# A change to a kernel

A Trainium2 kernel in raw Bass. Each change is traced through the code before it is run; then its result is given, and at the end why.

## The inputs

The reference program's inputs, by name, type and shape:

~~~text
L0_attn_x: float32 [4, 1024, 128]
L0_attn_Wq: float32 [1024, 128]
L0_attn_Wk: float32 [256, 128]
L0_attn_Wv: float32 [256, 128]
L0_attn_Wo: float32 [128, 1024]
L0_ffn_Wg: float32 [128, 8]
L0_ffn_W1: float32 [8, 128, 512]
L0_ffn_b1: float32 [8, 512]
L0_ffn_W2: float32 [8, 512, 128]
L0_ffn_b2: float32 [8, 128]
L0_c: float32 [4, 128]
L0_wmod: float32 [128, 768]
~~~

## The kernel

This version passes the check below. Parts that the changes do not touch are left out, as marked.

~~~python
from contextlib import ExitStack
import numpy as np
import concourse.bass as bass
from concourse import mybir
F32 = mybir.dt.float32
F32R = mybir.dt.float32r
BF16 = mybir.dt.bfloat16
I32 = mybir.dt.int32
U32 = mybir.dt.uint32
ALU = mybir.AluOpType
ACT = mybir.ActivationFunctionType
P = 128
BATCHES = 4
SEQ = 1024
HEADS, KV, D = 16, 4, 64
REP = HEADS // KV
SOFTCAP = 30.0
SCORE_SCALE = 1.0 / (D ** 0.5 * SOFTCAP)
EPS = 1e-5
EXPERTS, FF = 8, 512
FC = FF // P
TOKENS = BATCHES * SEQ
TILES = TOKENS // P
BATCH_TILES = SEQ // P
BLOCKS = TILES // 2
BT = 2 * P
CAP = TOKENS // EXPERTS
ST = CAP // P
HALF = P // 2
B = 32
HALVES = (slice(0, HALF), slice(HALF, P))
ROW_H, ROW_G, ROW_X, ROW_ID, ROW = 0, P, 2 * P, 3 * P, 400
# ... lines 33 to 41 stand in the diff
    ("k",): 4,
    ("logits", 0): 4, ("logits", 1): 2,
# ... lines 44 to 46 left out
    ("v",): 1,
    ("wo",): 1,
# ... lines 49 to 56 stand in the diff
    return t - (t + BATCH_TILES - 1) // BATCH_TILES
def mixes(t):
# ... lines 59 to 61 left out
def build(nc, x, wq, wk, wv, wo, wg, w1, b1, w2, b2, c, wmod, out):
# ... lines 63 to 65 left out
    with ctx:
# ... lines 67 to 72 left out
        def sems(*names):
            return [sem(n) for n in names]
        x_sb = sb("x_sb", [P, TILES, P])
        Q = sb("Q", [P, Q_RING, 2 * REP, BT])
        K = sb("K", [P, K_RING, 2, BT])
        V = sb("V", [P, V_RING, KV * D])
        VD = sb("VD", [P, VD_RING, KV * D])
        VM = sb("VM", [P, VM_RING, KV * D])
        PR = sb("PR", [P, P_RING, 2 * REP * P])
        PM = sb("PM", [P, P_RING, 2 * REP * P])
        O = sb("O", [P, 2, 2, REP * P])
        OH = sb("OH", [P, 2, 2, REP * P], F32R)
        OL = sb("OL", [P, 2, 2, REP * P], F32R)
# ... lines 86 to 88 left out
        R = sb("R", [P, REP * P])
# ... lines 90 to 95 left out
        WoH, WoL = sb("WoH", [P, 2 * REP, P], F32R), sb("WoL", [P, 2 * REP, P], F32R)
# ... lines 97 to 106 left out
        mod = sb("mod", [P, BATCHES, 3, P])
# ... lines 108 to 110 left out
        XN = sb("XN", [P, BT])
        XH, XL = sb("XH", [P, 2, BT], F32R), sb("XL", [P, 2, BT], F32R)
        stats1, mv1 = sb("stats1", [P, 2, 6]), sb("mv1", [P, TILES, 2])
        stats2, mv2 = sb("stats2", [P, 6]), sb("mv2", [P, TILES, 2])
        var1, rstd1, minus1, shift1 = sb("var1", [P, TILES]), sb("rstd1", [P, TILES]), sb("minus1", [P, TILES]), sb("shift1", [P, TILES])
        var2, rstd2 = sb("var2", [P, TILES]), sb("rstd2", [P, TILES])
        PAY = sb("PAY", [P, PAY_RING, ROW])
        h2T = sb("h2T", [P, P])
        logits, e8 = sb("logits", [P, TILES, 8]), sb("e8", [P, 8])
# ... lines 120 to 127 left out
        ident = sb("ident", [P, P])
        before = sb("before", [P, P])
        earlier = YT[:, 0:P]
# ... lines 131 to 133 left out
        neg_half = sb("neg_half", [P, 2])
# ... lines 135 to 137 left out
        rows = []
# ... lines 139 to 144 left out
        w2_sb = [at.rearrange("p (c n) -> p c n", n=P) for at in w2_at]
        w1_sb = w_stage[:, :].rearrange("p (e f) -> p e f", e=EXPERTS)
        hidden = [PM[:, 2 * n:2 * n + 2, :].rearrange("p a (b s) -> p (a b) s", s=CAP) for n in range(2)]
        xTH, xTL = xT[:, 0, :, :], xT[:, 1, :, :]
        w1H, w1L = (w[:, :].rearrange("p (n f) -> p n f", n=2) for w in (WqH, WqL))
        b2_row = V[:, 0:4, :].rearrange("p a (b n) -> p (a b) n", n=P)
        done_rows = [at[:, :].rearrange("p (s d) -> p s d", s=ST) for at in (sumsT, R)]
        own = pb("own", [P, 2, REP * P])
        turns = pb("turns", [P, 6, 512])
# ... lines 154 to 156 left out
        mod_out, empty_in, row_rest_in = sems("mod_out", "empty_in", "row_rest_in")
        pay_out = [sem(f"pay_out{n}") for n in range(PAY_RING)]
        x1_out = [sem(f"x1_out{n}") for n in range(PAY_RING)]
        rows_in = [sem(f"rows_in{n}") for n in range(EXPERTS)]
        w2_in = [sem(f"w2_in{n}") for n in range(EXPERTS)]
        mixed_in = [sem(f"mixed_in{n}") for n in range(VM_RING)]
        final_out = [sem(f"final_out{n}") for n in range(2)]
        consts, banks_cleared, c_exped, c_plus, c_inverted, silu_done, columns_done, rows_done, mod_kept, sa_kept, ca_kept = sems(
            "consts", "banks_cleared", "c_exped", "c_plus", "c_inverted", "silu_done", "columns_done", "rows_done", "mod_kept", "sa_kept", "ca_kept")
        cb_kept, sign_done, size_done, gate_half, gates_kept, weights_h, weights_l = sems(
            "cb_kept", "sign_done", "size_done", "gate_half", "gates_kept", "weights_h", "weights_l")
        ga_signed, ga_kept, ga_sized, ga_half, ga_done = sems("ga_signed", "ga_kept", "ga_sized", "ga_half", "ga_done")
        stats1_done, mv1_done, var1_done, rstd1_done, minus1_done, shift1_done, normed1, x_turned, xh_done, xf_done, xl_done = sems(
            "stats1_done", "mv1_done", "var1_done", "rstd1_done", "minus1_done", "shift1_done", "normed1", "x_turned", "xh_done", "xf_done", "xl_done")
        k_projected, k_kept, v_projected, v_kept, vd_done = sems("k_projected", "k_kept", "v_projected", "v_kept", "vd_done")
        q_projected = [sem(f"q_projected{g}") for g in range(KV)]
        q_kept = [sem(f"q_kept{n}") for n in range(KV)]
        scored, merged, tanhed, exped, masked, pv_done, summed = sems(
            "scored", "merged", "tanhed", "exped", "masked", "pv_done", "summed")
        sums_turned, inverted, spread_done, scaled, oh_done, ol_done = sems(
            "sums_turned", "inverted", "spread_done", "scaled", "oh_done", "ol_done")
        wo_done, yT_kept, y_turned, x1_done, stats2_done, mv2_done, var2_done, rstd2_done = sems(
            "wo_done", "yT_kept", "y_turned", "x1_done", "stats2_done", "mv2_done", "var2_done", "rstd2_done")
        n_done, m_done, h2_done, h2_turned, h2_kept, logits_done, l_kept, top_done, at_done, neg_done = sems(
            "n_done", "m_done", "h2_done", "h2_turned", "h2_kept", "logits_done", "l_kept", "top_done", "at_done", "neg_done")
        one_done, seen_done, e_done, gate_done, g_done, placed, slot_done, slot_i_done, id_done = sems(
            "one_done", "seen_done", "e_done", "gate_done", "g_done", "placed", "slot_done", "slot_i_done", "id_done")
# ... lines 184 to 189 stand in the diff
        stage_m = w_stage[:, (HEADS + 2 * KV) * D:(HEADS + 2 * KV) * D + 6 * P]
        stage_o = w_stage[:, EXPERTS * FF - HEADS * D:EXPERTS * FF].rearrange("p (i n) -> p i n", n=P)
        QH = HEADS * D // 2
        split = (
            (WkH[:, :], WkL[:, :], stage_k), (WqH[:, :QH], WqL[:, :QH], stage_q[:, :QH]), (WvH[:, :], WvL[:, :], stage_v),
            (WqH[:, QH:], WqL[:, QH:], stage_q[:, QH:]),
            (WoH[:, REP:, :], WoL[:, REP:, :], stage_o[:, REP:, :]), (WoH[:, :REP, :], WoL[:, :REP, :], stage_o[:, :REP, :]))
        SPLIT_K, SPLIT_Q0, SPLIT_V, SPLIT_Q1, SPLIT_O1, SPLIT_O0 = range(6)
        split_in = (wk_in, wq_in, wv_in, wq_in, wo_in, wo_in)
        CONSTS = 14
# ... lines 200 to 205 stand in the diff
            sorted_v = sorted_rows.rearrange("(e n p) r -> e p n r", e=EXPERTS, p=P)[:, :, 0:ST, :]
            sp.dma_start(x_sb[:, 0:BATCH_TILES, :], x_v[0]).then_inc(x_in[0], 16)
# ... lines 208 to 218 left out
            for e in range(EXPERTS):
                sp.dma_start(sorted_v[e], empty_row.unsqueeze(1).to_broadcast([P, ST, ROW])).then_inc(empty_in, 16)
# ... lines 221 to 224 left out
            sp.dma_start(mod[:, :, :, :].rearrange("p b j n -> p (b j n)"),
                         mod_dram.rearrange("b n -> (b n)").unsqueeze(0).to_broadcast([P, BATCHES * 3 * P])).then_inc(mod_in, 16)
# ... lines 227 to 238 left out
            def store_x(t):
                r = t % PAY_RING
                sp.wait_ge(x1_done, t + 1)
                sp.dma_start(out[t * P:(t + 1) * P, :], PAY[:, r, ROW_X:ROW_X + P]).then_inc(x1_out[r], 16)
            for e in range(-24, TILES - 14, 2):
# ... lines 244 to 251 left out
            sp.wait_ge(pv_done, TILES)
            sp.dma_start(b2_row, b2.unsqueeze(0).to_broadcast([P, EXPERTS, P])).then_inc(b2_in, 16)
            sp.wait_ge(empty_in, 16 * EXPERTS)
            sp.wait_ge(scored, 2 * TILES)
            for r in range(PAY_RING):
                sp.wait_ge(pay_out[r], 16 * (TILES // PAY_RING))
            for e in range(EXPERTS):
                if e == 0:
                    sp.dma_start(rows[e][:, :, 0:P], sorted_v[e][:, :, 0:P]).then_inc(rows_in[e], 16)
                    sp.dma_start(rows[e][:, :, P:ROW], sorted_v[e][:, :, P:ROW]).then_inc(row_rest_in, 16)
                    sp.wait_ge(oh_done, 2 * TILES)
                    sp.wait_ge(ol_done, 2 * TILES)
                    sp.wait_ge(summed, TILES)
                else:
                    sp.dma_start(rows[e], sorted_v[e]).then_inc(rows_in[e], 16)
                sp.dma_start(w2_sb[e], w2[e].rearrange("(c p) n -> p c n", p=P)).then_inc(w2_in[e], 16)
            for n in range(2):
                sp.wait_ge(final_out[n], 16 * ST * EXPERTS // 2)
# ... lines 270 to 276 stand in the diff
                return n, bank[use]
            def take_two(*use):
                n = HOME[use[0], use[1] % 2, *use[2:]]
# ... lines 280 to 282 left out
                bank[use] = turns[:, n:n + 2, :]
                return n, bank[use]
            def three_passes(dst, wh, wl, xh, xl):
                pe.matmul(dst, wh, xh, start=True, stop=False)
                pe.matmul(dst, wh, xl, start=False, stop=False)
                return pe.matmul(dst, wl, xh, start=False, stop=True)
            def turn_x(k):
                n, ps = take("x", k)
                pe.wait_ge(normed1, 2 * k + 2)
                for j in range(2):
                    last = pe.transpose(ps[:, j * P:(j + 1) * P], XN[:, j * P:(j + 1) * P], ident[:, :])
                last.then_inc(x_turned, 1)
                freed[n] = xl_done, k + 1
            def project_k(k):
                n, ps = take("k", k)
# ... lines 298 to 300 left out
                for c_ in range(2):
                    w = slice(c_ * P, (c_ + 1) * P)
                    last = three_passes(ps[:, c_ * BT:(c_ + 1) * BT], WkH[:, w], WkL[:, w], XH[:, k % 2, :], XL[:, k % 2, :])
                last.then_inc(k_projected, 1)
                freed[n] = k_kept, k + 1
            def project_v(k):
                n, ps = take("v", k)
# ... lines 308 to 310 left out
                for j in range(2):
                    tok, dst = slice(j * P, (j + 1) * P), ps[:, j * BT:(j + 1) * BT]
                    pe.matmul(dst, XH[:, k % 2, tok], WvH[:, :], start=True, stop=False)
                    pe.matmul(dst, XL[:, k % 2, tok], WvH[:, :], start=False, stop=False)
                    last = pe.matmul(dst, XH[:, k % 2, tok], WvL[:, :], start=False, stop=True)
                last.then_inc(v_projected, 1)
                freed[n] = v_kept, k + 1
            def project_q(k, g):
                n, ps = take("q", k, g)
# ... lines 320 to 322 left out
                for a in range(2):
                    w = slice((2 * g + a) * P, (2 * g + a + 1) * P)
                    last = three_passes(ps[:, a * BT:(a + 1) * BT], WqH[:, w], WqL[:, w], XH[:, k % 2, :], XL[:, k % 2, :])
                last.then_inc(q_projected[g], 1)
                freed[n] = q_kept[g], k + 1
            def score(t, h):
# ... lines 329 to 340 left out
                if first(t):
                    for half in range(2):
                        for a in range(2):
                            last = pe.matmul(own[HALVES[half], a, :].rearrange("p (r n) -> p r n", n=P),
# ... lines 345 to 347 left out
                n, ps = take_two("before", t, h)
# ... lines 349 to 352 left out
                for lo in range(P - B, -1, -B):
                    for a in range(2):
                        last = pe.matmul(ps[lo:lo + B, a, :].rearrange("p (r n) -> p r n", n=P)[:, :, 0:lo + B],
# ... lines 356 to 359 left out
            def attend(t):
                n, ps = take_two("pv", t)
# ... lines 362 to 373 left out
                for x in range(2):
                    for c in range(2):
                        v = V[:, t % V_RING, :] if first(t) else VM[:, t % VM_RING, :] if c else V[:, (t - 1) % V_RING, :]
                        for g in range(KV):
                            d = slice(g * D + 32 * x, g * D + 32 * x + 32)
                            last = pe.matmul(out_of(c, x, g), v[:, d], probabilities(PM if first(t) else PR, slice(0, P), g, c),
                                             start=(x == 0), stop=(x == 1 and first(t)), tile_position=(0, 32 * g))
                if not first(t):
                    for x in range(2):
                        for g in range(KV):
                            d = slice(g * D + 32 * x, g * D + 32 * x + 32)
                            for c in range(2):
                                last = pe.matmul(out_of(c, x, g), VD[HALVES[c], t % VD_RING, d], probabilities(PM, HALVES[c], g, c),
                                                 start=False, stop=(x == 1), tile_position=(HALF * c, 32 * g))
                last.then_inc(pv_done, 1)
                freed[n] = scaled, 2 * t + 1
                freed[n + 1] = scaled, 2 * t + 2
            def sums(t):
                n, ps = take("sums", t)
# ... lines 393 to 396 left out
                for g in range(KV):
                    p = (PM if first(t) else PR)[:, (2 * t + g // 2) % P_RING, :]
                    last = pe.matmul(ps[32 * g:32 * g + 32, :], ones32[:, :], p[:, (g % 2) * REP * P:(g % 2 + 1) * REP * P],
                                     start=True, stop=True, tile_position=(0, 32 * g))
                last.then_inc(summed, 1)
                freed[n] = sums_turned, t + 1
            def out_project(k):
# ... lines 404 to 416 stand in the diff
                n, ps = take("y", t)
                pe.wait_ge(yT_kept, t // 2 + 1)
                pe.transpose(ps[:, 0:P], YT[:, t % 2 * P:(t % 2 + 1) * P], ident[:, :]).then_inc(y_turned, 1)
                freed[n] = h2_done, t + 1
            def turn_h2(t):
                n, ps = take("h2", t)
                pe.wait_ge(h2_done, t + 1)
                pe.transpose(ps[:, 0:P], PAY[:, t % PAY_RING, ROW_H:ROW_H + P], ident[:, :]).then_inc(h2_turned, 1)
                freed[n] = h2_kept, t + 1
            def score_experts(t):
                n, ps = take("logits", t)
                pe.wait_ge(h2_kept, t + 1)
                pe.matmul(ps[:, 0:EXPERTS], h2T[:, :], Wg[:, :], start=True, stop=True).then_inc(logits_done, 1)
                freed[n] = l_kept, t + 1
            def count(t):
                n, ps = take("count", t)
                pe.wait_ge(one_done, t + 1)
                if t:
                    pe.wait_ge(seen_done, t)
                pe.matmul(ps[:, 0:EXPERTS], earlier_b[:, :], onehot[:, t, :], start=True, stop=False)
                pe.matmul(ps[:, 0:EXPERTS], ones_b[:, :], seen[:, t, :], start=False, stop=True).then_inc(placed, 1)
                freed[n] = slot_done, t + 1
            n, ps = take("columns")
# ... lines 440 to 442 left out
            for j in range(3):
                last = pe.matmul(ps[:, 4 * j:4 * j + BATCHES], stage_m[:, j * P:(j + 1) * P], siluT[:, :], start=True, stop=True)
            last.then_inc(columns_done, 1)
            freed[n] = ga_sized, 1
            n, ps = take("rows")
            pe.matmul(ps[0:BATCHES, 0:3 * P], siluT[:, :], stage_m[:, 3 * P:6 * P], start=True, stop=True).then_inc(rows_done, 1)
# ... lines 449 to 465 stand in the diff
                if is_tile(e + 14):
                    attend(e + 14)
                if is_tile(e + 16):
                    project_v(e // 2 + 8)
# ... lines 470 to 484 stand in the diff
                if is_tile(e + 18):
                    project_k(e // 2 + 9)
# ... lines 487 to 489 left out
                    attend(e + 15)
                if is_tile(e + 20):
# ... lines 492 to 499 stand in the diff
            def turn_rows(e):
                pe.wait_ge(rows_in[e], 16)
                if e >= 2:
                    pe.wait_ge(xTL_kept, e - 1)
                for s in range(ST):
                    last = pe.transpose(turn_banks[e % 2][:, s * P:(s + 1) * P], rows[e][:, s, ROW_H:ROW_H + P], ident[:, :])
                last.then_inc(rows_turned, 1)
            def up(e):
                pe.wait_ge(xTL_kept, e + 1)
                pe.wait_ge(w1L_kept, e + 1)
                for f in range(FC):
                    w = slice(f * P, (f + 1) * P)
                    if e:
                        pe.wait_ge(relu_done, FC * (e - 1) + f + 1)
                    three_passes(up_banks[f], w1H[:, e % 2, w], w1L[:, e % 2, w], xTH[:, e % 2, :],
                                 xTL[:, e % 2, :]).then_inc(up_done, 1)
            def down(e):
                pe.wait_ge(relu_done, FC * (e + 1))
                pe.wait_ge(w2_in[e], 16)
                for pair in range(2):
                    if e:
                        pe.wait_ge(b2_added, 2 * (e - 1) + pair + 1)
                    for s in (2 * pair, 2 * pair + 1):
                        for f in range(FC):
# ... lines 524 to 529 stand in the diff
            for e in range(1, EXPERTS - 1):
                up(e)
                turn_rows(e + 1)
# ... lines 533 to 539 stand in the diff
                act.activation(split[i][0], split[i][2], ACT.Copy).then_inc(weights_h, 1)
            def normalise1(t):
# ... lines 542 to 547 left out
            def high_x(k):
# ... lines 549 to 557 left out
                act.activation(XH[:, k % 2, :], bank["x", k][:, 0:BT], ACT.Identity, bias=sa_col[:, b:b + 1],
# ... lines 559 to 607 left out
            def keep_h2(t):
                act.wait_ge(h2_turned, t + 1)
                if t:
                    act.wait_ge(logits_done, t)
                act.activation(h2T[:, :], bank["h2", t][:, 0:P], ACT.Copy).then_inc(h2_kept, 1)
            def gate_row(t):
                act.wait_ge(gate_done, t + 1)
                if t == 0:
                    act.wait_ge(mod_in, 16)
                    act.wait_ge(empty_in, 16 * EXPERTS)
                if t >= PAY_RING:
                    act.wait_ge(pay_out[t % PAY_RING], 16 * (t // PAY_RING))
                act.activation(PAY[:, t % PAY_RING, ROW_G:ROW_G + P], mod[:, t // BATCH_TILES, 2, :], ACT.Copy,
                               scale=gate[:, t:t + 1]).then_inc(g_done, 1)
            def exp_gate(t):
                act.wait_ge(neg_done, t + 1)
                if t:
                    act.wait_ge(e_done, t)
                act.activation(e8[:, :], logits[:, t, :], ACT.Exp, bias=neg_top[:, t:t + 1],
                               accum_out=e_sum[:, t:t + 1]).then_inc(e_done, 1)
# ... lines 628 to 634 left out
            act.activation(mod3_flat, bank["rows",][0:BATCHES, 0:3 * P], ACT.Copy).then_inc(mod_kept, 1)
            for e in range(-18, TILES - 4, 2):
                if is_tile(e + 10):
# ... lines 638 to 644 stand in the diff
                if is_tile(e + 12):
                    keep_q(e // 2 + 6, 1)
# ... lines 647 to 653 left out
                    keep_q(e // 2 + 6, 3)
                if is_tile(e + 9):
# ... lines 656 to 669 stand in the diff
                if is_tile(e + 16):
# ... lines 671 to 673 left out
                if is_tile(e + 12):
# ... lines 675 to 696 stand in the diff
                act.activation(w1H[:, e % 2, :], w1_sb[:, e, :], ACT.Copy).then_inc(w1H_kept, 1)
            def high_rows(e):
                act.wait_ge(rows_turned, e + 1)
                if e >= 2:
                    act.wait_ge(up_done, FC * (e - 1))
                act.activation(xTH[:, e % 2, :], turn_banks[e % 2], ACT.Copy).then_inc(xTH_kept, 1)
            def relu(e):
                if e >= 2:
                    act.wait_ge(down_done, 2 * (e - 1))
                for f in range(FC):
                    act.wait_ge(up_done, FC * e + f + 1)
                    act.activation(hidden[e % 2][:, f, :], up_banks[f], ACT.Relu, bias=b1_col[:, e, f:f + 1]).then_inc(relu_done, 1)
            act.wait_ge(w1_in, 16)
            act.wait_ge(rest_in, 32)
            act.wait_ge(masked, 2 * TILES)
# ... lines 712 to 721 left out
        def program_dve(dve):
# ... lines 723 to 773 left out
            def add_x(t):
                r = t % PAY_RING
                dve.wait_ge(y_turned, t + 1)
                if t >= PAY_RING:
                    dve.wait_ge(pay_out[r], 16 * (t // PAY_RING))
                    dve.wait_ge(x1_out[r], 16 * (t // PAY_RING))
                elif t == 0:
                    dve.wait_ge(empty_in, 16 * EXPERTS)
                dve.tensor_tensor(PAY[:, r, ROW_X:ROW_X + P], bank["y", t][:, 0:P], x_sb[:, t, :], ALU.add).then_inc(x1_done, 1)
            def measure2(t):
                dve.wait_ge(x1_done, t + 1)
                if t:
                    dve.wait_ge(mv2_done, t)
                dve.bn_stats(stats2[:, :], PAY[:, t % PAY_RING, ROW_X:ROW_X + P]).then_inc(stats2_done, 1)
            def gather2(t):
                dve.wait_ge(stats2_done, t + 1)
                dve.bn_aggr(mv2[:, t, :], stats2[:, :]).then_inc(mv2_done, 1)
            def normalise2(t):
                dve.wait_ge(rstd2_done, t + 1)
                dve.tensor_scalar(bank["y", t][:, P:2 * P], PAY[:, t % PAY_RING, ROW_X:ROW_X + P], mv2[:, t, 0:1], rstd2[:, t:t + 1],
                                  ALU.subtract, ALU.mult).then_inc(n_done, 1)
            def modulate2(t):
                n = bank["y", t][:, P:2 * P]
                dve.wait_ge(n_done, t + 1)
                if t == 0:
                    dve.wait_ge(mod_in, 16)
                dve.tensor_tensor(n, n, mod[:, t // BATCH_TILES, 1, :], ALU.mult).then_inc(m_done, 1)
            def shift2(t):
                dve.wait_ge(m_done, t + 1)
                dve.tensor_tensor(PAY[:, t % PAY_RING, ROW_H:ROW_H + P], bank["y", t][:, P:2 * P], mod[:, t // BATCH_TILES, 0, :],
                                  ALU.add).then_inc(h2_done, 1)
            def keep_logits(t):
                dve.wait_ge(logits_done, t + 1)
                dve.tensor_copy(logits[:, t, :], bank["logits", t][:, 0:EXPERTS]).then_inc(l_kept, 1)
            def top8(t):
                dve.wait_ge(l_kept, t + 1)
                dve.max(top[:, t, :], logits[:, t, :]).then_inc(top_done, 1)
            def which(t):
                dve.wait_ge(top_done, t + 1)
                dve.max_index(top_at[:, t, :], top[:, t, :], logits[:, t, :]).then_inc(at_done, 1)
            def negate(t):
                dve.wait_ge(top_done, t + 1)
                dve.tensor_scalar(neg_top[:, t:t + 1], top[:, t, 0:1], -1.0, None, ALU.mult).then_inc(neg_done, 1)
            def invert_gate(t):
                dve.wait_ge(e_done, t + 1)
                dve.reciprocal(gate[:, t:t + 1], e_sum[:, t:t + 1]).then_inc(gate_done, 1)
            def locate(t):
                dve.wait_ge(placed, t + 1)
                if t:
                    dve.wait_ge(slot_done, t)
                dve.tensor_tensor_reduce(out=prod8[:, :], in0=bank["count", t][:, 0:EXPERTS], in1=onehot[:, t, :], scale=1.0,
                                         scalar=0.0, op0=ALU.mult, op1=ALU.add, accum_out=slot[:, t:t + 1]).then_inc(slot_done, 1)
            def prepare_silu():
# ... lines 827 to 831 left out
                dve.tensor_tensor(siluT[:, :], cT[:, :], c_r[:, :], ALU.mult).then_inc(silu_done, 1)
            def keep_columns():
                col = bank["columns",]
                dve.wait_ge(columns_done, 1)
                dve.tensor_copy(sa_col[:, :], col[:, 0:BATCHES]).then_inc(sa_kept, 1)
                dve.tensor_scalar(ca_col[:, :], col[:, 4:4 + BATCHES], 1.0, None, ALU.add).then_inc(ca_kept, 1)
# ... lines 838 to 840 left out
                dve.scalar_tensor_tensor(ga_size[:, :], ga_col[:, :], -1.0, col[:, 8:8 + BATCHES], ALU.mult, ALU.max).then_inc(ga_sized, 1)
                dve.wait_ge(ga_signed, 1)
                dve.wait_ge(ga_sized, 1)
                dve.scalar_tensor_tensor(ga_size[:, :], ga_size[:, :], 0.25, ga_sign[:, :], ALU.max, ALU.mult).then_inc(ga_half, 1)
                dve.wait_ge(ga_half, 1)
                dve.tensor_scalar(ga_col[:, :], ga_size[:, :], 2.0, None, ALU.mult).then_inc(ga_done, 1)
            def prepare_mod():
                gate_b = mod3[:, 2, :]
                dve.wait_ge(mod_kept, 1)
                dve.tensor_scalar(mod3[:, 1, :], mod3[:, 1, :], 1.0, None, ALU.add).then_inc(cb_kept, 1)
                dve.tensor_scalar(sign_b, gate_b, 0.0, 0.5, ALU.is_ge, ALU.subtract).then_inc(sign_done, 1)
                dve.scalar_tensor_tensor(size_b, gate_b, -1.0, gate_b, ALU.mult, ALU.max).then_inc(size_done, 1)
                dve.wait_ge(sign_done, 1)
                dve.wait_ge(size_done, 1)
                dve.scalar_tensor_tensor(size_b, size_b, 0.25, sign_b, ALU.max, ALU.mult).then_inc(gate_half, 1)
                dve.wait_ge(gate_half, 1)
                dve.tensor_scalar(gate_b, size_b, 2.0, None, ALU.mult).then_inc(gates_kept, 1)
# ... lines 858 to 864 stand in the diff
                    split_low(SPLIT_O0)
                if is_tile(e + 10):
                    scale(e + 10, 0)
# ... lines 868 to 899 stand in the diff
                if is_tile(e + 22):
                    measure1(e + 22)
# ... lines 902 to 908 stand in the diff
                if is_tile(e + 11):
# ... lines 910 to 919 left out
                    prepare_mod()
# ... lines 921 to 951 stand in the diff
            def low_rows(e):
                dve.wait_ge(xTH_kept, e + 1)
                dve.tensor_tensor(xTL[:, e % 2, :], turn_banks[e % 2], xTH[:, e % 2, :].bitcast(F32), ALU.subtract).then_inc(xTL_kept, 1)
            def finish(e):
                for pair in range(2):
                    n = 2 * e + pair + 1
                    tiles = slice(2 * pair, 2 * pair + 2)
                    dst, rw = done_rows[e % 2][:, tiles, :], rows[e][:, tiles, :]
                    dve.wait_ge(down_done, n)
                    if e == 0:
                        dve.wait_ge(b2_in, 16)
                        dve.wait_ge(row_rest_in, 16)
                    if e >= 2:
                        dve.wait_ge(final_out[e % 2], 16 * ST * (e // 2))
                    dve.tensor_tensor(dst, down_banks[pair][:, 0:2 * P].rearrange("p (s d) -> p s d", s=2),
                                      b2_row[:, e, :].unsqueeze(1).to_broadcast([P, 2, P]), ALU.add).then_inc(b2_added, 1)
                    dve.wait_ge(b2_added, n)
# ... lines 969 to 974 stand in the diff
            low_rows(1)
            for e in range(1, EXPERTS - 1):
# ... lines 977 to 984 stand in the diff
            pool.memset(ones_b[:, :], 1.0).then_inc(consts, 1)
            pool.memset(neg_half[:, :], -0.5).then_inc(consts, 1)
            pool.memset(PAY[:, :, :], 0.0).then_inc(consts, 1)
            pool.wait_ge(consts, 1)
            pool.affine_select(out=ident[:, :], in_=zeros[:, :], compare_op=ALU.not_equal, fill=1.0, base=0,
# ... lines 990 to 997 left out
            pool.iota(tok_id[:, :], pattern=[[P, TILES]], base=0, channel_multiplier=1).then_inc(consts, 1)
            pool.wait_ge(consts, 10)
            pool.tensor_copy(iota8[:, :], iota8i[:, :]).then_inc(consts, 1)
            pool.tensor_scalar(seen[:, 0, :], iota8i[:, :], float(TOKENS // P), None, ALU.mult).then_inc(consts, 1)
            pool.tensor_copy(earlier_b[:, :], earlier).then_inc(consts, 1)
            def rstd1_of(k):
                s = slice(2 * k, 2 * k + 2)
                pool.wait_ge(mv1_done, 2 * k + 2)
                pool.tensor_scalar(var1[:, s], mv1[:, s, 1], EPS, 1.0, ALU.add, ALU.mult).then_inc(var1_done, 1)
                pool.tensor_scalar(minus1[:, s], mv1[:, s, 0], -1.0, None, ALU.mult).then_inc(minus1_done, 1)
                pool.wait_ge(var1_done, k + 1)
                pool.tensor_tensor(rstd1[:, s], var1[:, s], neg_half[:, :], ALU.pow).then_inc(rstd1_done, 1)
                pool.wait_ge(rstd1_done, k + 1)
                pool.wait_ge(minus1_done, k + 1)
                pool.tensor_tensor(shift1[:, s], minus1[:, s], rstd1[:, s], ALU.mult).then_inc(shift1_done, 1)
# ... lines 1013 to 1036 left out
            def rstd2_of(t):
                pool.wait_ge(mv2_done, t + 1)
                pool.tensor_scalar(var2[:, t:t + 1], mv2[:, t, 1:2], EPS, 1.0, ALU.add, ALU.mult).then_inc(var2_done, 1)
                pool.wait_ge(var2_done, t + 1)
                pool.tensor_tensor(rstd2[:, t:t + 1], var2[:, t:t + 1], neg_half[:, 0:1], ALU.pow).then_inc(rstd2_done, 1)
            def mark(t):
                pool.wait_ge(at_done, t + 1)
                pool.tensor_scalar(onehot[:, t, :], iota8[:, :], top_at[:, t, 0:1], None, ALU.is_equal).then_inc(one_done, 1)
            def number_slot(t):
                pool.wait_ge(slot_done, t + 1)
                pool.tensor_copy(slot_i[:, t:t + 1], slot[:, t:t + 1]).then_inc(slot_i_done, 1)
            def add_seen(t):
                pool.wait_ge(one_done, t + 1)
                if t:
                    pool.wait_ge(seen_done, t)
                pool.tensor_tensor(seen[:, t + 1, :], seen[:, t, :], onehot[:, t, :], ALU.add).then_inc(seen_done, 1)
# ... lines 1053 to 1059 left out
            def scatter(t):
                r = t % PAY_RING
                pool.wait_ge(id_done, t + 1)
                pool.wait_ge(slot_i_done, t + 1)
                pool.wait_ge(g_done, t + 1)
                pool.indirect_dma_start(sorted_rows, bass.IndirectOffsetOnAxis(ap=slot_i[:, t:t + 1], axis=0), PAY[:, r, :], None,
                                        bounds_check=EXPERTS * TOKENS - 1, oob_is_err=False).then_inc(pay_out[r], 16)
# ... lines 1067 to 1084 stand in the diff
                    mask(e + 10, 1)
                if is_tile(e + 11):
                    differ(e + 11)
                if is_tile(e + 9):
                    low_o(e + 9, 0)
# ... lines 1090 to 1116 stand in the diff
        block = ctx.enter_context(nc.Block())
        block.tensor(program_pe)
# ... lines 1119 to 1122 left out
def kernel(L0_attn_x, L0_attn_Wq, L0_attn_Wk, L0_attn_Wv, L0_attn_Wo, L0_ffn_Wg, L0_ffn_W1, L0_ffn_b1,
# ... lines 1124 to 1127 left out
    arrays = {
        "x": ascon(L0_attn_x).reshape(TOKENS, P),
        "wq": ascon(np.transpose(np.reshape(L0_attn_Wq, (2, 2, REP, D, P)), (4, 0, 2, 1, 3))).reshape(P, HEADS * D),
        "wk": ascon(np.transpose(L0_attn_Wk)),
        "wv": ascon(np.transpose(L0_attn_Wv)),
        "wo": ascon(np.transpose(np.reshape(np.transpose(L0_attn_Wo), (KV, REP, 2, 32, P)), (0, 3, 2, 1, 4))).reshape(P, HEADS * D),
        "wg": ascon(L0_ffn_Wg),
        "w1": ascon(L0_ffn_W1),
        "b1": ascon(np.transpose(np.reshape(L0_ffn_b1, (EXPERTS, FC, P)), (2, 0, 1))),
# ... lines 1137 to 1147 left out
~~~

## The check

Each version is built for the chip and then run in the instruction-level simulator with its race detector on. The run must end, and the outputs must be finite and agree with the reference within bounds. A version can fail by a data race, a semaphore race, a deadlock, NaN or inf, wrong values, a read of memory that it has not written, or a refusal by the build. The simulator fills memory that was never written with NaN and refuses most reads of bytes that still belong to an earlier tile.

## Change 1, to the kernel above

~~~diff
--- before.py
+++ after.py
@@ -33,9 +33,10 @@
 NO_TOKEN = 1 << 20
 K_RING, Q_RING, V_RING, VD_RING, VM_RING, P_RING, PAY_RING = 3, 2, 6, 4, 4, 4, 4
 LAST = TILES - 1
+LAST_TWO = (TILES - 2, TILES - 1)
 OF_TILES = ("before", "pv", "sums", "y", "h2", "logits", "count")
 HOME = {
-    ("columns",): 0, ("rows",): 1,
+    ("columns",): 0, ("rows",): 1, ("warm",): 5,
     ("before", 0, 0): 2, ("before", 0, 1): 2, ("before", 1, 0): 2, ("before", 1, 1): 1,
     ("count", 0): 2, ("count", 1): 1,
     ("h2", 0): 4, ("h2", 1): 4,
@@ -49,8 +50,11 @@
     ("x",): 1,
     ("y", 0): 1, ("y", 1): 0,
 }
+LAST_HOME = {("y", 0): 0, ("y", 1): 2, ("h2", 0): 3, ("h2", 1): 4, ("logits", 0): 5, ("logits", 1): 0, ("count", 0): 3, ("count", 1): 4}
 def is_tile(t):
     return 0 <= t < TILES
+def in_turn(t):
+    return 0 <= t < TILES - 2
 def first(t):
     return t % BATCH_TILES == 0
 def later_tiles(t):
@@ -184,6 +188,7 @@
         rows_turned, xTH_kept, xTL_kept, w1H_kept, w1L_kept, up_done, relu_done, down_done, b2_added, g_scaled, x_added = sems(
             "rows_turned", "xTH_kept", "xTL_kept", "w1H_kept", "w1L_kept", "up_done", "relu_done", "down_done", "b2_added",
             "g_scaled", "x_added")
+        more_scaled, more_done = sems("more_scaled", "more_done")
         stage_q = w_stage[:, 0:HEADS * D]
         stage_k = w_stage[:, HEADS * D:(HEADS + KV) * D]
         stage_v = w_stage[:, (HEADS + KV) * D:(HEADS + 2 * KV) * D]
@@ -200,6 +205,7 @@
         turn_banks = [turns[:, n, :] for n in (0, 1)]
         up_banks = [own[:, 0, :], own[:, 1, :], turns[:, 2, :], turns[:, 3, :]]
         down_banks = [turns[:, n, :] for n in (4, 5)]
+        last_banks = [turns[:, n, :] for n in (4, 5, 0, 1)]
         bank = {}
         def program_sp(sp):
             x_v = x.rearrange("(b t p) d -> b p t d", t=BATCH_TILES, p=P)
@@ -270,7 +276,10 @@
         def program_pe(pe):
             freed = [None] * 6
             def take(*use):
-                n = HOME[use[0], *(use[1] % 2, *use[2:])] if use[0] in OF_TILES else HOME[use[0], *use[2:]]
+                if use[1:] in ((TILES - 2,), (TILES - 1,)) and (use[0], use[1] % 2) in LAST_HOME:
+                    n = LAST_HOME[use[0], use[1] % 2]
+                else:
+                    n = HOME[use[0], *(use[1] % 2, *use[2:])] if use[0] in OF_TILES else HOME[use[0], *use[2:]]
                 if freed[n] is not None:
                     pe.wait_ge(freed[n][0], freed[n][1])
                 bank[use] = turns[:, n, :]
@@ -404,13 +413,15 @@
                 n, ps = take("wo", k)
                 if k == 0:
                     pe.wait_ge(weights_l, SPLIT_O0 + 1)
+                y = ps[:, 0:BT]
+                pe.wait_ge(oh_done, 4 * k + 4)
+                for i in range(2 * REP):
+                    oh = OH[:, :, :, i * HALF:(i + 1) * HALF]
+                    pe.matmul(y, WoH[:, i, :], oh, start=(i == 0), stop=False)
+                    pe.matmul(y, WoL[:, i, :], oh, start=False, stop=False)
                 pe.wait_ge(ol_done, 4 * k + 4)
-                y = ps[:, 0:BT]
                 for i in range(2 * REP):
-                    oh, ol = (o[:, :, :, i * HALF:(i + 1) * HALF] for o in (OH, OL))
-                    pe.matmul(y, WoH[:, i, :], oh, start=(i == 0), stop=False)
-                    pe.matmul(y, WoH[:, i, :], ol, start=False, stop=False)
-                    last = pe.matmul(y, WoL[:, i, :], oh, start=False, stop=(i == 2 * REP - 1))
+                    last = pe.matmul(y, WoH[:, i, :], OL[:, :, :, i * HALF:(i + 1) * HALF], start=False, stop=(i == 2 * REP - 1))
                 last.then_inc(wo_done, 1)
                 freed[n] = yT_kept, k + 1
             def turn_y(t):
@@ -449,17 +460,17 @@
             freed[n] = mod_kept, 1
             pe.wait_ge(consts, CONSTS)
             for e in range(-20, TILES - 8, 2):
-                if is_tile(e + 10):
+                if in_turn(e + 10):
                     turn_h2(e + 10)
                 if is_tile(e + 16):
                     project_q(e // 2 + 8, 1)
                     project_q(e // 2 + 8, 0)
                     project_q(e // 2 + 8, 3)
-                if is_tile(e + 9):
+                if in_turn(e + 9):
                     count(e + 9)
                 if is_tile(e + 14):
                     sums(e + 14)
-                if is_tile(e + 10):
+                if in_turn(e + 10):
                     score_experts(e + 10)
                 if is_tile(e + 15):
                     score(e + 15, 1)
@@ -470,15 +481,15 @@
                     score(e + 16, 0)
                 if is_tile(e + 12):
                     out_project(e // 2 + 6)
-                if is_tile(e + 10):
+                if in_turn(e + 10):
                     count(e + 10)
-                if is_tile(e + 11):
+                if in_turn(e + 11):
                     turn_h2(e + 11)
                 if is_tile(e + 18):
                     project_q(e // 2 + 9, 2)
-                if is_tile(e + 12):
+                if in_turn(e + 12):
                     turn_y(e + 12)
-                if is_tile(e + 11):
+                if in_turn(e + 11):
                     score_experts(e + 11)
                 if is_tile(e + 15):
                     sums(e + 15)
@@ -492,8 +503,19 @@
                     turn_x(e // 2 + 10)
                 if is_tile(e + 17):
                     score(e + 17, 0)
-                if is_tile(e + 13):
+                if in_turn(e + 13):
                     turn_y(e + 13)
+            for t in LAST_TWO:
+                turn_y(t)
+            for t in LAST_TWO:
+                turn_h2(t)
+            for t in LAST_TWO:
+                score_experts(t)
+            for t in LAST_TWO:
+                count(t)
+            n, ps = take("warm")
+            for i in range(5):
+                pe.matmul(ps[:, :], ident[:, :], mod[:, :, :, :].rearrange("p b j n -> p (b j n)")[:, 0:512], start=True, stop=True)
             for n in range(6):
                 pe.wait_ge(freed[n][0], freed[n][1])
             pe.wait_ge(tanhed, 2 * TILES)
@@ -524,6 +546,17 @@
                             last = pe.matmul(down_banks[pair][:, s % 2 * P:(s % 2 + 1) * P], hidden[e % 2][:, f, s * P:(s + 1) * P],
                                              w2_sb[e][:, f, :], start=(f == 0), stop=(f == FC - 1))
                     last.then_inc(down_done, 1)
+            def down_last():
+                e = EXPERTS - 1
+                pe.wait_ge(w2_in[e], 16)
+                pe.wait_ge(relu_done, FC * (e + 1))
+                for s in range(ST):
+                    if s < 2:
+                        pe.wait_ge(b2_added, 2 * (e - 1) + s + 1)
+                    for f in range(FC):
+                        last = pe.matmul(last_banks[s][:, 0:P], hidden[e % 2][:, f, s * P:(s + 1) * P], w2_sb[e][:, f, :],
+                                         start=(f == 0), stop=(f == FC - 1))
+                    last.then_inc(down_done, 1)
             turn_rows(0)
             up(0)
             turn_rows(1)
@@ -533,7 +566,7 @@
                 down(e - 1)
             down(EXPERTS - 2)
             up(EXPERTS - 1)
-            down(EXPERTS - 1)
+            down_last()
         def program_act(act):
             def split_high(i):
                 act.wait_ge(split_in[i], 16)
@@ -638,7 +671,7 @@
                     expose(e + 10, 1)
                 if is_tile(e + 9):
                     high_o(e + 9, 0)
-                if is_tile(e + 6):
+                if in_turn(e + 6):
                     keep_h2(e + 6)
                 if is_tile(e + 14):
                     high_x(e // 2 + 7)
@@ -656,14 +689,14 @@
                     high_o(e + 9, 1)
                 if is_tile(e + 11):
                     weigh(e + 11, 1)
-                if is_tile(e + 5):
+                if in_turn(e + 5):
                     gate_row(e + 5)
                 if e == -12:
                     split_high(SPLIT_O1)
                     split_high(SPLIT_O0)
                 if is_tile(e + 12):
                     keep_v(e // 2 + 6)
-                if is_tile(e + 6):
+                if in_turn(e + 6):
                     exp_gate(e + 6)
                 if is_tile(e + 11):
                     expose(e + 11, 1)
@@ -675,22 +708,28 @@
                     weigh(e + 12, 0)
                 if is_tile(e + 8):
                     keep_y(e // 2 + 4)
-                if is_tile(e + 7):
+                if in_turn(e + 7):
                     keep_h2(e + 7)
-                if is_tile(e + 6):
+                if in_turn(e + 6):
                     gate_row(e + 6)
                 if is_tile(e + 14):
                     keep_q(e // 2 + 7, 2)
                     keep_k(e // 2 + 7)
                 if is_tile(e + 10):
                     high_o(e + 10, 0)
-                if is_tile(e + 7):
+                if in_turn(e + 7):
                     exp_gate(e + 7)
                 if is_tile(e + 10):
                     high_o(e + 10, 1)
                 if is_tile(e + 12):
                     weigh(e + 12, 1)
                     expose(e + 12, 0)
+            for t in LAST_TWO:
+                keep_h2(t)
+            for t in LAST_TWO:
+                exp_gate(t)
+            for t in LAST_TWO:
+                gate_row(t)
             def split_w1(e):
                 if e >= 2:
                     act.wait_ge(up_done, FC * (e - 1))
@@ -858,7 +897,7 @@
             dve.memset(turns[:, 0:4, :], 0.0).then_inc(banks_cleared, 1)
             prepare_silu()
             for e in range(-24, TILES - 6, 2):
-                if is_tile(e + 6):
+                if in_turn(e + 6):
                     negate(e + 6)
                 if e == -10:
                     split_low(SPLIT_O1)
@@ -868,32 +907,32 @@
                     scale(e + 10, 1)
                 if is_tile(e + 12):
                     merge(e + 12, 0)
-                if is_tile(e + 7):
+                if in_turn(e + 7):
                     normalise2(e + 7)
                     modulate2(e + 7)
                     shift2(e + 7)
-                if is_tile(e + 6):
+                if in_turn(e + 6):
                     locate(e + 6)
                     invert_gate(e + 6)
-                if is_tile(e + 8):
+                if in_turn(e + 8):
                     add_x(e + 8)
                     measure2(e + 8)
-                if is_tile(e + 7):
+                if in_turn(e + 7):
                     keep_logits(e + 7)
-                if is_tile(e + 8):
+                if in_turn(e + 8):
                     gather2(e + 8)
-                if is_tile(e + 7):
+                if in_turn(e + 7):
                     top8(e + 7)
                     negate(e + 7)
                 if is_tile(e + 11):
                     turn_sums(e + 11)
-                if is_tile(e + 8):
+                if in_turn(e + 8):
                     normalise2(e + 8)
-                if is_tile(e + 7):
+                if in_turn(e + 7):
                     which(e + 7)
                 if is_tile(e + 21):
                     gather1(e + 21)
-                if is_tile(e + 8):
+                if in_turn(e + 8):
                     modulate2(e + 8)
                 if is_tile(e + 12):
                     merge(e + 12, 1)
@@ -902,7 +941,7 @@
                 if is_tile(e + 11):
                     invert(e + 11)
                     spread(e + 11)
-                if is_tile(e + 8):
+                if in_turn(e + 8):
                     shift2(e + 8)
                 if is_tile(e + 23):
                     measure1(e + 23)
@@ -921,31 +960,47 @@
                 if is_tile(e + 16):
                     full_x(e // 2 + 8)
                     low_x(e // 2 + 8)
-                if is_tile(e + 9):
+                if in_turn(e + 9):
                     add_x(e + 9)
-                if is_tile(e + 7):
+                if in_turn(e + 7):
                     invert_gate(e + 7)
-                if is_tile(e + 9):
+                if in_turn(e + 9):
                     measure2(e + 9)
-                if is_tile(e + 7):
+                if in_turn(e + 7):
                     locate(e + 7)
-                if is_tile(e + 9):
+                if in_turn(e + 9):
                     gather2(e + 9)
                 if is_tile(e + 12):
                     turn_sums(e + 12)
-                if is_tile(e + 8):
+                if in_turn(e + 8):
                     keep_logits(e + 8)
                 if is_tile(e + 22):
                     gather1(e + 22)
                 if is_tile(e + 12):
                     invert(e + 12)
-                if is_tile(e + 8):
+                if in_turn(e + 8):
                     top8(e + 8)
                     which(e + 8)
                 if is_tile(e + 13):
                     merge(e + 13, 1)
                 if is_tile(e + 12):
                     spread(e + 12)
+            for t in LAST_TWO:
+                add_x(t)
+                measure2(t)
+                gather2(t)
+            for t in LAST_TWO:
+                normalise2(t)
+                modulate2(t)
+                shift2(t)
+            for t in LAST_TWO:
+                keep_logits(t)
+                top8(t)
+                which(t)
+                negate(t)
+            for t in LAST_TWO:
+                locate(t)
+                invert_gate(t)
             def low_w1(e):
                 dve.wait_ge(w1H_kept, e + 1)
                 dve.tensor_tensor(w1L[:, e % 2, :], w1_sb[:, e, :], w1H[:, e % 2, :].bitcast(F32), ALU.subtract).then_inc(w1L_kept, 1)
@@ -969,6 +1024,25 @@
                     dve.tensor_tensor(dst, dst, rw[:, :, ROW_G:ROW_G + P], ALU.mult).then_inc(g_scaled, 1)
                     dve.wait_ge(g_scaled, n)
                     dve.tensor_tensor(dst, dst, rw[:, :, ROW_X:ROW_X + P], ALU.add).then_inc(x_added, 1)
+            def prepare_last():
+                rw, more = rows[EXPERTS - 1], VM[:, 0:2, :].rearrange("p a (b n) -> p (a b) n", n=P)
+                dve.wait_ge(rows_in[EXPERTS - 1], 16)
+                dve.tensor_tensor(more, rw[:, :, ROW_G:ROW_G + P], b2_row[:, EXPERTS - 1, :].unsqueeze(1).to_broadcast([P, ST, P]),
+                                  ALU.mult).then_inc(more_scaled, 1)
+                dve.wait_ge(more_scaled, 1)
+                dve.tensor_tensor(more, more, rw[:, :, ROW_X:ROW_X + P], ALU.add).then_inc(more_done, 1)
+            def finish_last():
+                e = EXPERTS - 1
+                more = VM[:, 0:2, :].rearrange("p a (b n) -> p (a b) n", n=P)
+                dve.wait_ge(more_done, 1)
+                dve.wait_ge(final_out[e % 2], 16 * ST * (e // 2))
+                for s in range(ST):
+                    dst = done_rows[e % 2][:, s, :]
+                    dve.wait_ge(down_done, 2 * e + s + 1)
+                    dve.tensor_tensor(dst, last_banks[s][:, 0:P], rows[e][:, s, ROW_G:ROW_G + P],
+                                      ALU.mult).then_inc(g_scaled, 1)
+                    dve.wait_ge(g_scaled, 2 * e + s + 1)
+                    dve.tensor_tensor(dst, dst, more[:, s, :], ALU.add).then_inc(x_added, 1)
             low_w1(0)
             low_w1(1)
             low_rows(0)
@@ -977,8 +1051,9 @@
                 low_w1(e + 1)
                 low_rows(e + 1)
                 finish(e - 1)
+            prepare_last()
             finish(EXPERTS - 2)
-            finish(EXPERTS - 1)
+            finish_last()
         def program_pool(pool):
             pool.memset(zeros[:, :], 0.0).then_inc(consts, 1)
             pool.memset(ones32[:, :], 1.0).then_inc(consts, 1)
@@ -1067,18 +1142,18 @@
             for e in range(-16, TILES - 4, 2):
                 if is_tile(e + 9):
                     mask(e + 9, 1)
-                if is_tile(e + 6):
+                if in_turn(e + 6):
                     rstd2_of(e + 6)
                 if is_tile(e + 16):
                     rstd1_of(e // 2 + 8)
                 if is_tile(e + 10):
                     differ(e + 10)
-                if is_tile(e + 4):
+                if in_turn(e + 4):
                     scatter(e + 4)
                 if is_tile(e + 8):
                     low_o(e + 8, 0)
                     low_o(e + 8, 1)
-                if is_tile(e + 5):
+                if in_turn(e + 5):
                     mark(e + 5)
                 if is_tile(e + 10):
                     mask(e + 10, 0)
@@ -1090,27 +1165,42 @@
                     low_o(e + 9, 1)
                 if is_tile(e + 6):
                     name_row(e + 6)
-                if is_tile(e + 5):
+                if in_turn(e + 5):
                     add_seen(e + 5)
                     number_slot(e + 5)
+                if in_turn(e + 7):
+                    rstd2_of(e + 7)
                 if is_tile(e + 7):
-                    rstd2_of(e + 7)
                     name_row(e + 7)
-                if is_tile(e + 6):
+                if in_turn(e + 6):
                     mark(e + 6)
-                if is_tile(e + 5):
+                if in_turn(e + 5):
                     scatter(e + 5)
                 if is_tile(e + 11):
                     mask(e + 11, 0)
-                if is_tile(e + 6):
+                if in_turn(e + 6):
                     add_seen(e + 6)
                     number_slot(e + 6)
+            s = slice(TILES - 2, TILES)
+            pool.wait_ge(mv2_done, TILES)
+            pool.tensor_scalar(var2[:, s], mv2[:, s, 1], EPS, 1.0, ALU.add, ALU.mult).then_inc(var2_done, 2)
+            pool.wait_ge(var2_done, TILES)
+            pool.tensor_tensor(rstd2[:, s], var2[:, s], neg_half[:, :], ALU.pow).then_inc(rstd2_done, 2)
+            for t in LAST_TWO:
+                mark(t)
+                add_seen(t)
+            for t in LAST_TWO:
+                number_slot(t)
+                scatter(t)
             for r in range(PAY_RING):
                 pool.wait_ge(x1_out[r], 16 * (TILES // PAY_RING))
             for e in range(EXPERTS):
                 for pair in range(2):
-                    pool.wait_ge(x_added, 2 * e + pair + 1)
+                    if e < EXPERTS - 1:
+                        pool.wait_ge(x_added, 2 * e + pair + 1)
                     for s in (2 * pair, 2 * pair + 1):
+                        if e == EXPERTS - 1:
+                            pool.wait_ge(x_added, 2 * e + s + 1)
                         pool.indirect_dma_start(
                             out, bass.IndirectOffsetOnAxis(ap=rows[e][:, s, ROW_ID:ROW_ID + 1].bitcast(I32), axis=0),
                             done_rows[e % 2][:, s, :], None, bounds_check=TOKENS - 1, oob_is_err=False).then_inc(final_out[e % 2], 16)
~~~

### Trace

1. Hunks, in the diff's order.
- Constants: `LAST_TWO` = (30, 31), `LAST_HOME`, a `("warm",): 5` home, and `in_turn(t)`, true for t below 30.
- Semaphores `more_scaled` and `more_done`; `last_banks` = turns 4, 5, 0, 1.
- `take`: tiles 30 and 31 use `LAST_HOME` for y, h2, logits and count.
- `out_project`: all OH products first, then the OL products.
- PE: routing work of tiles 30 and 31 moves behind the loop, followed by five warm matmuls (bank 5, `ident`, `mod`).
- `down_last`: one bank and one `down_done` per s.
- ACT, DVE, Pool: the same move of tiles 30 and 31; Pool handles rstd2 of both with increments of 2.
- DVE: `prepare_last` (into VM) and `finish_last`; Pool's last scatters wait once per s.

2. `take`. For `("y", 30)`, `use[1:]` is (30,) and the key ("y", 0) gives bank 0. For `("x", k)`, k ends at 15, so it never matches. `("sums", 30)` is not in `LAST_HOME` and falls to HOME. `("warm",)` has `use[1:]` = () and `HOME[use[0], *use[2:]]` is the key ("warm",), which exists. The lookups resolve.

3. `out_project`. Could a read of OH or OL precede its data? `pe.wait_ge(oh_done, 4 * k + 4)` stands before the first OH read, and `ol_done` with the same count before the first OL read. One group: start at i = 0, stop at the last OL product, all into `y`. The sum keeps its three terms per i. `wo_done` still comes from the last matmul, and matmuls complete in program order, so it covers the reads of both buffers.

4. Does each loop still serve tile 29 and nothing twice?
- PE, last e = 22: `turn_h2` 28 and 29 at e = 18, `count(28)` at 18, `count(29)` at 20.
- ACT, last e = 26: `keep_h2` 28 and 29 at 22, `gate_row(28)` at 22, `gate_row(29)` at 24.
- DVE, last e = 24: `locate` 28 and 29 at 22.
- Pool, last e = 26: `scatter` 28 and 29 at 24.

The tails do 30 and 31 once each. `name_row` 30 and 31 stay in Pool's loop at e = 24; the visible waits for its row are left out, but its place relative to `scatter(26)` and `scatter(27)`, both at e = 22, is unchanged.

5. Do the tails deadlock?
- DVE `add_x(30)` needs `y_turned` 31, and `pay_out[2]` and `x1_out[2]` at 112. PE `turn_y(30)` needs `yT_kept` 16 from `keep_y(15)`, ACT's e = 22. `scatter(26)` is in Pool's loop. SP's placement of `store_x` is left out.
- DVE reaches `gather2(31)` without any rstd2 of the tail. Pool waits `mv2_done` 32, adds 2 to `var2_done` (30 to 32), waits 32, adds 2 to `rstd2_done`. DVE `normalise2(30)` waits 31 and passes at 32.
- PE `turn_h2(30)` and `turn_h2(31)` wait `h2_done` 31 and 32. ACT `keep_h2(30)` gives `h2_kept` 31, PE `score_experts(30)` gives `logits_done` 31, which `keep_h2(31)` waits for before overwriting the single h2T. Then `score_experts(31)` runs.
- DVE gives `at_done` 31 and 32; Pool `mark(30)`, `add_seen(30)`, `mark(31)`, `add_seen(31)`; PE `count(31)` needs `one_done` 32 and `seen_done` 31; DVE `locate`, then Pool `number_slot`.
- ACT `exp_gate(30)` needs `neg_done` 31, DVE `invert_gate(30)` needs `e_done` 31, ACT `gate_row(30)` needs `gate_done` 31, Pool `scatter(30)` needs `g_done` 31.

No wait points back at something behind it on its own queue.

6. Is an increment of 2 on a Pool instruction usable? The Trainium skill's overview says compute semaphores increment by 1; it describes no refusal of a larger value. For ordering, both columns are written by the one instruction and the count moves only on its completion, so no other increment can meet `rstd2_done` 31. Whether the builder limits the amount is not shown; some risk stays. The operands `mv2[:, s, 1]` and `neg_half[:, :]` have two columns each, matching `var2[:, s]`.

7. Banks in the tail. y30 in 0, y31 in 2, h2 in 3 and 4, logits in 5 and 0, counts in 3 and 4. Does logits 31 meet DVE still in bank 0? y30 left `freed[0]` = (`h2_done`, 31), and `shift2(30)` is DVE's last access there. Counts wait `h2_kept` 31 and 32. DVE's writes to columns P to 2P of bank 2 come after `y_turned` 32, and PE's next use of that bank follows `h2_done` 32 in the final `freed` waits. No two engines meet in one bank.

8. Warm matmuls. Bank 5 is taken after `l_kept` 31, when DVE has read logits 30. Output is [128, 512] fp32, one full bank; both operands are F32 in SBUF. Who wrote `mod` before? The DMA with `mod_in`, waited for by DVE in `modulate2(0)` and followed by `h2_done`, which PE waited for. Could a later DMA overwrite `mod` under this read? SP waits for `pay_out`, which does not cover the warm matmuls, so it matters whether `rows` or `w2_at` use `mod`. Those lines (139 to 144) are left out; nothing printed puts either there. The next writer of bank 5 is PE itself in `down`, in program order.

9. `down_last`, e = 7. s = 0 (bank 4) waits `b2_added` 13, s = 1 (bank 5) waits 14; these are `finish(6)`'s two reads of exactly those banks. s = 2 and s = 3 have no wait: are banks 0 and 1 free? They last held the turned rows of experts 6 and 7. ACT reads them first, then DVE `low_rows`, and `up(7)` waited `xTL_kept` 8 earlier on PE. That closes both. `down_done` goes 14 to 15, 16, 17, 18, and `finish_last` waits `2 * e + s + 1` = 15 to 18. Each group starts with start=True in its own bank.

10. `prepare_last`. It waits `rows_in[7]`, whose DMA brings the full row. `b2_row` was waited for in `finish(0)`. `more` is VM[:, 0:2, :], 512 floats, viewed as [P, 4, 128], matching the row slices. VM's attention reads ended before `pv_done` 32, which DVE has passed through scaling. Whether `w2_at` uses VM lies in the same omitted lines; the printed aliases, apart from `more`, do not use VM. Each read after write has its wait: `more_scaled`, then `more_done`.

11. `finish_last`. The value is down·G + (G·b2 + X), equal to (down + b2)·G + X. `g_scaled` reaches 14 after `finish(6)`, then 15 to 18, each waited for. `final_out[1]` at 192 covers experts 1, 3 and 5 before R is overwritten; Pool cannot issue expert 7's scatter before `x_added` 15. Pool waits 15 to 18 and total scatters stay four per expert, so SP's 256 on each `final_out` is still reached. Each tensor operation has at most one PSUM input.

12. Weighing: the printed lines show no fault. The riskiest new access is `down_last` writing banks 0 and 1 without its own wait, closed by `pe.wait_ge(xTL_kept, e + 1)` in `up(7)`. What remains open is the omitted placement of `rows` and `w2_at` against VM and `mod`, and the increment of 2. The forecast is that the version passes.

Verdict before the run: it passes the check (chance of passing: 82 in 100).

### Result

The version passed the check.

## Why change 1 passed

A near version failed with a data race:

~~~text
PsumBankConflict: PSUM bank conflict (core 0): DVE READ(turns) and the earlier PE WRITE(turns) both use PSUM bank 6, partitions 0-31, and nothing orders them: the earlier instruction is PE instruction #3425 and engine DVE is only synchronized with PE instructions through #3421.
Prior Instruction I-4668 :  PE Matmult out=[dt.float32@turns_set+2176:[[3072, 128], [1, 128]]] in=[dt.float32@VD_set+896:[[1024, 128], [1, 128]], dt.float32@PM_set+3712:[[4096, 128], [1, 128]]] start_tensor_calc=False stop_tensor_calc=True tile_size=(128, 128) tile_position=(0, 0)  update:S[down_done]++1
[cut]
~~~

From that version to this one:

~~~diff
--- before.py
+++ after.py
@@ -206,4 +206,5 @@
         up_banks = [own[:, 0, :], own[:, 1, :], turns[:, 2, :], turns[:, 3, :]]
         down_banks = [turns[:, n, :] for n in (4, 5)]
+        last_banks = [turns[:, n, :] for n in (4, 5, 0, 1)]
         bank = {}
         def program_sp(sp):
@@ -542,9 +543,18 @@
                         pe.wait_ge(b2_added, 2 * (e - 1) + pair + 1)
                     for s in (2 * pair, 2 * pair + 1):
-                        if e == EXPERTS - 1 and s % 2:
-                            last.then_inc(down_done, 1)
                         for f in range(FC):
                             last = pe.matmul(down_banks[pair][:, s % 2 * P:(s % 2 + 1) * P], hidden[e % 2][:, f, s * P:(s + 1) * P],
                                              w2_sb[e][:, f, :], start=(f == 0), stop=(f == FC - 1))
+                    last.then_inc(down_done, 1)
+            def down_last():
+                e = EXPERTS - 1
+                pe.wait_ge(w2_in[e], 16)
+                pe.wait_ge(relu_done, FC * (e + 1))
+                for s in range(ST):
+                    if s < 2:
+                        pe.wait_ge(b2_added, 2 * (e - 1) + s + 1)
+                    for f in range(FC):
+                        last = pe.matmul(last_banks[s][:, 0:P], hidden[e % 2][:, f, s * P:(s + 1) * P], w2_sb[e][:, f, :],
+                                         start=(f == 0), stop=(f == FC - 1))
                     last.then_inc(down_done, 1)
             turn_rows(0)
@@ -557,5 +567,5 @@
             down(EXPERTS - 2)
             up(EXPERTS - 1)
-            down(EXPERTS - 1)
+            down_last()
         def program_act(act):
             def split_high(i):
@@ -1030,5 +1040,5 @@
                     dst = done_rows[e % 2][:, s, :]
                     dve.wait_ge(down_done, 2 * e + s + 1)
-                    dve.tensor_tensor(dst, down_banks[s // 2][:, s % 2 * P:(s % 2 + 1) * P], rows[e][:, s, ROW_G:ROW_G + P],
+                    dve.tensor_tensor(dst, last_banks[s][:, 0:P], rows[e][:, s, ROW_G:ROW_G + P],
                                       ALU.mult).then_inc(g_scaled, 1)
                     dve.wait_ge(g_scaled, 2 * e + s + 1)
~~~

The place most easily broken is the last expert, where `finish_last` reads each 128-column result as soon as its own `down_done` arrives, while PE goes on to the next s. `last_banks = [turns[:, n, :] for n in (4, 5, 0, 1)]` keeps this right: after the increment to 15, 16 or 17, PE's next four matmuls go to a different bank from the one DVE reads.

The near version released s = 0 at the same early point, but s = 0 and s = 1 shared `down_banks[0]`. The message's write, turns+2176, is 4 × 512 + 128: turns 4, column 128, the s = 1 half. DVE was synchronized through #3421; #3425 is four instructions later, matching FC = 4, and its update on `down_done` marks the end of s = 1. The DVE instruction is not named; it is likely the s = 0 multiply, waiting for 15. The columns differ, but the bank is shared.

The rule is the Trainium skill's PSUM page, and the message agrees: two engines on one bank and quadrant must be ordered, whatever the addresses. Banks 0 and 1 are free because `up(7)` waited for `xTL_kept` 8, and banks 4 and 5 through `b2_added` 13 and 14. In `down`, the increment comes only after both halves of a bank.

The trace in hindsight. The forecast was right. Step 9 decided it: it put each group "in its own bank", traced `down_done` 15 to 18, and closed banks 0 and 1 by `xTL_kept` 8. It did not say what those separate banks prevent, namely DVE reading tile s while PE writes tile s + 1; step 12 ranked the missing wait on banks 0 and 1 instead.

Steps 8 and 10 rested on the left-out `rows` and `w2_at`, and step 10 also on the unprinted scaling waits. The pass settles for the simulator that neither alias spoils `mod` or VM, and the near message shows an operand of that matmul in VD. The build also accepts step 6's increment of 2; its behaviour on a chip was not run.

To carry over. When a change signals completion per tile instead of per bank, check which PSUM banks the producer writes after each increment: the consumer's read must lie in another bank or quadrant or be ordered with those writes, even if the columns are disjoint.
